# A change to a kernel

A Trainium2 kernel in raw Bass. Each change is traced through the code before it is run; then its result is given, and at the end why.

## The inputs

From the reference program:

~~~python
kernel_name = 'mk_gnn_preln_d2_gnn_r32_e38fb3'
~~~

The reference program's inputs, by name, type and shape:

~~~text
x: float32 [3125, 128]
src: int32 [103125]
dst: int32 [103125]
edge_type_8: int32 [103125]
L0_gnn_W_l1: float32 [128, 128]
L0_gnn_W_r1: float32 [128, 128]
L0_gnn_b1: float32 [128]
L0_gnn_W_l2: float32 [128, 128]
L0_gnn_W_r2: float32 [128, 128]
L0_gnn_b2: float32 [128]
L1_gnn_w1: float32 [8, 128, 128]
L1_gnn_sl1: float32 [128, 128]
L1_gnn_b1: float32 [128]
L1_gnn_w2: float32 [8, 128, 128]
L1_gnn_sl2: float32 [128, 128]
L1_gnn_b2: float32 [128]
~~~

## The kernel

This version passes the check below. Parts that the changes do not touch are left out, as marked.

~~~python
from contextlib import ExitStack
import concourse.bass as bass
from concourse import mybir
F32 = mybir.dt.float32
BF16 = mybir.dt.bfloat16
I32 = mybir.dt.int32
ALU = mybir.AluOpType
ACT = mybir.ActivationFunctionType
AX = mybir.AxisListType
P = 128
D = 128
NODES = 3125
NA, NB = 125, 25
EDGES = 103125
K = -(-EDGES // P)
TAIL = EDGES - (P - 1) * K
RELS = 8
GROUP = 31
SLOTS = 2
TURNS = K // (GROUP * SLOTS)
SUBS = [(0, 8), (8, 8), (16, 8), (24, 7)]
BLK = 5
BLKS = NB // BLK
HI, LO = 49, 64
CLASSES = NODES + 1
REC = 4
EMPTY_ROW = P * K
LN_EPS = 1e-5
NORM_EPS = 1e-12
CREDIT = SLOTS * GROUP
EDGE_CONSTS, CONSTS = 5, 14
N_WEIGHTS = 4 * 2 + 2 + 2
assert K == GROUP * SLOTS * TURNS and NA * NB == NODES and SUBS[-1][0] + SUBS[-1][1] == GROUP
class Steps:
    def __init__(self):
        self.base, self.here, self.i, self.per = 0, 0, None, 0
    def loop(self, i, per):
        self.base, self.here, self.i, self.per = self.base + self.here, 0, i, per
    def end_loop(self, turns):
        assert self.here == self.per, (self.here, self.per)
        self.base, self.here, self.i = self.base + turns * self.per, 0, None
    def next(self):
        self.here += 1
        return self.base + self.here if self.i is None else self.i * self.per + (self.base + self.here)
def build(nc, x, src, dst, edge_type_8, W_l1, W_r1, sb1, W_l2, W_r2, sb2, w1, sl1, rb1, w2, sl2, rb2, out):
    with ExitStack() as ctx:
        def sb(name, shape, dt=F32):
            return ctx.enter_context(nc.sbuf_tensor(name, shape, dt))
        def sem(name):
            return ctx.enter_context(nc.semaphore(name))
        def scratch(name, shape, dt=F32):
            return nc.dram_tensor(name, shape, dt).ap()
# ... lines 53 to 58 left out
        src_t = sb("src_t", [P, K], I32)
        dst_t = sb("dst_t", [P, K], I32)
        typ_t = sb("typ_t", [P, K], I32)
        prev_last = sb("prev_last", [P, 1], I32)
        dst_hi = sb("dst_hi", [P, K], I32)
        dst_lo = sb("dst_lo", [P, K], I32)
        rel_idx = sb("rel_idx", [P, K], I32)
        same = sb("same", [P, K])
        idx_ring = sb("idx_ring", [P, SLOTS, GROUP], I32)
        ring = sb("ring", [P, SLOTS, GROUP, D])
        spare = ring[:, 0, :, :].rearrange("p k d -> p (k d)")
# ... lines 70 to 74 left out
        ends = sb("ends", [NA, NB, D])
# ... lines 76 to 79 left out
        hit_w = sb("hit_w", [P, K * REC])
# ... lines 81 to 86 left out
        hot_hi = sb("hot_hi", [P, GROUP, HI], BF16)
        hot_lo = sb("hot_lo", [P, GROUP, LO], BF16)
# ... lines 89 to 91 left out
        ident = sb("ident", [P, P])
        ones = sb("ones", [P, P])
        upper = sb("upper", [HI, HI])
        hist = sb("hist", [HI, LO])
        cum = sb("cum", [HI, LO])
# ... lines 97 to 102 left out
        passes_last = sb("passes_last", [P, 1])
        passes_w = sb("passes_w", [P, P])
        passes_b = sb("passes_b", [P, P])
        scr1 = sb("scr1", [P, K])
        unsorted_p = sb("unsorted_p", [P, 2])
        unsorted_i = sb("unsorted_i", [1, 1], I32)
        carry_t = sb("carry_t", [P, P])
# ... lines 110 to 113 left out
        agg = sb("agg", [NA, BLK, D])
# ... lines 115 to 117 left out
        cen = sb("cen", [NA, BLK, D])
        h_t = sb("h_t", [NA, BLK, D])
        h_tr = sb("h_tr", [P, BLK, P])
        res = sb("res", [NA, BLK, D])
        st = sb("st", [NA, 4, BLK])
        eps_c = sb("eps_c", [NA, 1])
        xt_out = sb("xt_out", [NA, BLK, RELS * D])
        w_l = [None, sb("w_l1", [D, D]), sb("w_l2", [D, D])]
        w_self = [sb(f"w_self{t}", [D, D]) for t in range(4)]
        b_self = [sb(f"b_self{t}", [NA, D]) for t in range(4)]
        w_rel = [None, None, sb("w_rel2", [D, RELS, D]), sb("w_rel3", [D, RELS, D])]
        ps = ctx.enter_context(nc.psum_tensor("ps", [P, 8, 512], F32))
        flat = ps[:, :, :].rearrange("p b n -> p (b n)")
        ps_c = flat[:, 0:BLK * P].rearrange("p (j n) -> p j n", n=P)
        ps_t = flat[:, 1024:1024 + BLK * P].rearrange("p (j n) -> p j n", n=P)
        ps_o = flat[:, 2048:2048 + BLK * P].rearrange("p (j n) -> p j n", n=P)
        ps_xa, ps_xb = ps[:, 6, :], ps[:, 7, :]
        ps_hist = ps[0:HI, 6, 0:LO]
        ps_seen = flat[:, 0:CLASSES]
        ps_small = ps[:, 7, 0:8]
        edges_in = sem("edges_in")
# ... lines 139 to 157 left out
        records_in = sem("records_in")
        edges_sorted = sem("edges_sorted")
        idx_ready = sem("idx_ready")
        idx_staged = sem("idx_staged")
        group_begun = sem("group_begun")
        landed = [[sem(f"landed{s}{q}") for q in range(len(SUBS))] for s in range(SLOTS)]
        scan_done = sem("scan_done")
        stored = [sem(f"stored{s}") for s in range(SLOTS)]
        hot_ready = sem("hot_ready")
        hist_part = sem("hist_part")
        hist_added = sem("hist_added")
        base_ready = sem("base_ready")
        tot_ready = sem("tot_ready")
# ... lines 171 to 176 left out
        passes_bc = sem("passes_bc")
# ... lines 178 to 185 left out
        agg_ready = sem("agg_ready")
# ... lines 187 to 191 left out
        h_ready = sem("h_ready")
        h_t_full = sem("h_t_full")
        h_t_sb = sem("h_t_sb")
# ... lines 195 to 201 left out
        res_out = sem("res_out")
        def run_idx(l):
            return src_t if l < 2 else rel_idx
        def pipeline(eng, turn, steps=None, per=0):
            turn(0, None)
            with eng.Fori(0, BLKS - 1) as u:
                if steps:
                    steps.loop(u, per)
                turn(u + 1, u)
                if steps:
                    steps.end_loop(BLKS - 1)
            turn(None, BLKS - 1)
        def unsorted(eng):
            eng.wait_ge(check_int, 1)
            return eng.value_load(unsorted_i[:, :], min_val=0, max_val=P * K)
        block = ctx.enter_context(nc.Block())
        @block.sync
        def _(sp):
# ... lines 220 to 242 left out
            def store_runs(l, first=0, last=TURNS):
                rows = run_rows[l][0:P * K, :].rearrange("(p k) d -> p k d", k=K)
                with sp.Fori(first, last) as i:
                    for s in range(SLOTS):
                        for k0, kn in SUBS:
                            at = s * GROUP + k0
                            sp.wait_ge(scan_done, i * (SLOTS * GROUP) + (CREDIT + K * l + at + kn))
                            sp.dma_start(rows[:, bass.ds(i * (SLOTS * GROUP) + at, kn), :],
# ... lines 251 to 290 left out
                sp.wait_ge(table_out[t], 16 * BLKS + 1)
            sp.wait_ge(zero_out, 64)
            for s in range(SLOTS):
                sp.wait_ge(stored[s], 16 * len(SUBS) * TURNS * 4 + 1)
            for j in range(BLK):
                sp.wait_ge(xt_stored[j], 16 * BLKS * 2 + 1)
        @block.gpsimd
        def _(pool):
            made = Steps()
            def const(instruction):
                instruction.then_inc(consts_ready, 1)
                pool.wait_ge(consts_ready, made.next())
# ... lines 303 to 321 left out
                                     pattern=[[1, P]], channel_multiplier=-1))
            const(pool.affine_select(out=after_w[:, :], in_=ones[:, :], compare_op=ALU.is_ge, fill=0.0, base=0,
                                     pattern=[[-1, P]], channel_multiplier=1))
            assert made.here == CONSTS
            def gather_runs(l):
                with pool.Fori(0, TURNS) as i:
                    for s in range(SLOTS):
                        g = i * SLOTS + s
                        pool.wait_ge(idx_staged, g + (SLOTS * TURNS * l + 1))
                        pool.wait_ge(stored[s], i * (16 * len(SUBS)) + (16 * len(SUBS) * TURNS * l + 1))
                        pool.wait_ge(scan_done, g * GROUP + (CREDIT + K * l - GROUP + SUBS[0][1]))
                        pool.sem_inc(group_begun, 1)
                        for q, (k0, kn) in enumerate(SUBS):
                            for k in range(k0, k0 + kn):
                                pool.indirect_dma_start(
                                    out=ring[:, s, k, :], out_offset=None, in_=table[l],
                                    in_offset=bass.IndirectOffsetOnAxis(ap=idx_ring[:, s, k:k + 1], axis=0),
                                ).then_inc(landed[s][q], 16)
            def gather_ends(l):
                for s in range(SLOTS):
                    pool.wait_ge(stored[s], 16 * len(SUBS) * TURNS * (l + 1) + 1)
                if l == 0:
                    pool.wait_ge(zero_out, 64)
                    pool.wait_ge(idx_in, 16)
                else:
                    pool.wait_ge(agg_ready, BLKS * l + 1)
                for b in range(NB):
                    i, j = b // BLK, b % BLK
                    if i:
                        pool.wait_ge(end_row[j], 16 * (BLKS * l + i))
                    pool.indirect_dma_start(
                        out=ends[:, b, :], out_offset=None, in_=run_rows[l],
                        in_offset=bass.IndirectOffsetOnAxis(ap=end_idx[:, b:b + 1], axis=0),
                    ).then_inc(end_row[j], 16)
# ... lines 356 to 376 left out
        def _(act):
            def stage_idx(l):
                with act.Fori(0, TURNS) as i:
                    for s in range(SLOTS):
                        g = i * SLOTS + s
                        act.wait_ge(scan_done, g * GROUP + (K * l + CREDIT - GROUP))
                        act.copy(idx_ring[:, s, :], run_idx(l)[:, bass.ds(g * GROUP, GROUP)]).then_inc(idx_staged, 1)
            def blocks(t):
                per, base = {0: (1, 0), 1: (1, BLKS), 2: (2, 2 * BLKS)}.get(t, (0, 0))
                def copy_products(before, tiles):
                    for j in tiles:
                        m = before * BLK + (NB * (t - 2) + j)
                        act.wait_ge(xt_stored[j], before * 16 + (16 * BLKS * (t - 2) + 1))
                        for half, (full, copied) in enumerate(((xta_full, xta_sb), (xtb_full, xtb_sb))):
                            act.wait_ge(full, m + 1)
                            act.copy(xt_out[:, j, half * 512:half * 512 + 512],
                                     ps[0:NA, 6 + half, :]).then_inc(copied, 1)
                def root(k, r, layer_norm):
                    act.wait_ge(sq_ready, k * per + (base + r + 1))
                    if layer_norm:
                        act.activation(st[:, 2, :], st[:, 1, :], ACT.Sqrt, bias=eps_c[:, :],
                                       scale=1.0 / D).then_inc(root_ready, 1)
                    else:
                        act.activation(st[:, 2, :], st[:, 1, :], ACT.Sqrt).then_inc(root_ready, 1)
                def turn(k, before):
                    products = t >= 2 and before is not None
                    if products:
                        copy_products(before, (0,))
                    if k is not None and t in (1, 2):
                        act.wait_ge(agg_t_full, k + (BLKS * (t - 1) + 1))
                        act.copy(agg_t[:, :, 0:NA], ps_t[:, :, 0:NA]).then_inc(agg_t_sb, 1)
                    if products:
                        copy_products(before, (1, 2))
                    if k is not None and t in (0, 1, 2):
                        root(k, 0, t == 0)
                    if products:
                        copy_products(before, (3,))
                    if k is not None and t == 2:
                        root(k, 1, True)
                    if products:
                        copy_products(before, (4,))
                    if k is not None:
                        act.wait_ge(h_t_full, k + (BLKS * t + 2))
                        act.copy(h_tr[:, :, 0:NA], ps_t[:, :, 0:NA]).then_inc(h_t_sb, 1)
                pipeline(act, turn)
            act.wait_ge(consts_ready, CONSTS)
            blocks(0)
            with act.If(unsorted(act) != 0):
                act.wait_ge(edges_sorted, 1)
            act.wait_ge(edges_in, 16 * 7)
            stage_idx(0)
            blocks(1)
            stage_idx(1)
            blocks(2)
            act.wait_ge(idx_ready, 1)
            stage_idx(2)
            blocks(3)
            stage_idx(3)
        @block.tensor
        def _(pe):
            def count_before():
                chunks = [(c, min(512, CLASSES - c)) for c in range(0, CLASSES, 512)]
                def add(weights, start):
                    for c, width in chunks:
                        mm = pe.matmul(ps_seen[:, c:c + width], weights[:, :], hot[:, c:c + width],
                                       start=start, stop=True, skip_group_check=True)
                    return mm
                pe.wait_ge(sort_begun, 1)
                add(before_w, True).then_inc(seen_cleared, 1)
                with pe.Fori(0, K) as i:
                    pe.wait_ge(hot_made, i + 1)
                    add(before_w, False).then_inc(ranked, 1)
                    pe.wait_ge(rank_read, i + 1)
                    add(after_w, False).then_inc(counted, 1)
            def hist_groups():
                with pe.Fori(0, TURNS) as i:
                    for s in range(SLOTS):
                        g = i * SLOTS + s
                        pe.wait_ge(hot_ready, g * 2 + 2)
                        pe.wait_ge(hist_added, g + 1)
                        for k in range(GROUP):
                            mm = pe.matmul(ps_hist, hot_hi[:, k, :], hot_lo[:, k, :],
                                           start=(k == 0), stop=(k == GROUP - 1))
                        mm.then_inc(hist_part, 1)
                pe.wait_ge(tot_ready, 1)
                pe.matmul(ps_small[0:HI, 0:1], upper[:, :], cum[:, LO - 1:LO],
                          start=True, stop=True).then_inc(base_ready, 1)
            def carries(l):
                pe.wait_ge(last_copied, l + 1)
                pe.transpose(ps_t[:, 0, :], last_rows[:, :], ident[:, :]).then_inc(last_t, 1)
                pe.wait_ge(carry_scanned, l + 1)
                pe.transpose(ps_t[:, 1, :], carry_t[:, :], ident[:, :]).then_inc(carry_back, 1)
                pe.wait_ge(carry_split, l + 1)
# ... lines 470 to 527 left out
                count_before()
                pe.wait_ge(edges_sorted, 1)
            pe.wait_ge(passes_ready, 1)
            pe.matmul(ps_c[:, 0, :], passes_w[:, :], ident[:, :], start=True, stop=True).then_inc(passes_bc, 1)
            hist_groups()
            for t in range(1, 5):
                carries(t - 1)
                if t == 1:
                    pe.wait_ge(span_ready, 1)
                blocks(t)
        @block.vector
        def _(dve):
            v = Steps()
            def step(instruction):
                instruction.then_inc(vec, 1)
                dve.wait_ge(vec, v.next())
            def over(column):
                return column.unsqueeze(2).broadcast_to([NA, BLK, D])
            def blocks(t):
                op = ALU.max if t < 3 else ALU.add
                def turn(k, before):
                    roots = {0: (1, 0), 1: (1, BLKS), 2: (2, 2 * BLKS)}.get(t)
                    if k is not None:
                        tiles = bass.ds(k * BLK, BLK)
# ... lines 552 to 564 left out
                                          b_self[t][:, :].unsqueeze(1).broadcast_to([NA, BLK, D]),
                                          ALU.add).then_inc(self_sb, 1)
                        dve.wait_ge(self_sb, before + (BLKS * t + 2))
                    if k is None:
                        return
                    if t in (1, 2):
                        dve.wait_ge(prod_full, n)
                        step(dve.tensor_tensor(o_t[:, :, :], ps_o[0:NA, :, :], selfs, ALU.add))
                        step(dve.tensor_tensor(sq_t[:, :, :], o_t[:, :, :], o_t[:, :, :], ALU.mult))
                        dve.tensor_reduce(st[:, 1, :], sq_t[:, :, :], AX.X, ALU.add).then_inc(sq_ready, 1)
                        dve.wait_ge(root_ready, k * roots[0] + (roots[1] + 1))
                        step(dve.tensor_scalar(st[:, 3, :], st[:, 2, :], NORM_EPS, None, ALU.max))
# ... lines 577 to 611 left out
            def one_hots(g):
                dve.wait_ge(hist_part, g + 1)
                for hot, part, n in ((hot_hi, dst_hi, HI), (hot_lo, dst_lo, LO)):
                    dve.tensor_tensor(hot[:, :, :],
                                      part[:, bass.ds(g * GROUP, GROUP)].unsqueeze(2).broadcast_to([P, GROUP, n]),
                                      iota_f[:, 0:n].unsqueeze(1).broadcast_to([P, GROUP, n]),
                                      ALU.is_equal).then_inc(hot_ready, 1)
            def scan_group(l, i, s):
                g = i * SLOTS + s
                for q, (k0, kn) in enumerate(SUBS):
                    dve.wait_ge(landed[s][q], i * (16 * kn) + 16 * kn * (TURNS * l + 1))
                    for k in range(k0, k0 + kn):
                        before = ring[:, s, k - 1, :] if k else ring[:, 1 - s, GROUP - 1, :]
                        at = g * GROUP + k
                        dve.wait_ge(scan_done, at + (CREDIT + K * l))
                        dve.scalar_tensor_tensor(out=ring[:, s, k, :], in0=before,
                                                 scalar=same[:, bass.ds(at, 1)], in1=ring[:, s, k, :],
                                                 op0=ALU.mult, op1=ALU.max if l < 2 else ALU.add).then_inc(scan_done, 1)
            def scan_runs(l, first, last):
                with dve.Fori(first, last) as i:
                    for s in range(SLOTS):
                        scan_group(l, i, s)
            def keep_last(l):
                dve.wait_ge(scan_done, CREDIT + K * (l + 1))
                dve.tensor_copy(last_rows[:, :], ring[:, SLOTS - 1, GROUP - 1, :]).then_inc(last_copied, 1)
            def count_groups(g):
                for c in (g * 2, g * 2 + 1):
                    one_hots(c)
                    dve.wait_ge(hist_part, c + 2)
                    dve.tensor_tensor(hist[:, :], hist[:, :], ps_hist, ALU.add).then_inc(hist_added, 1)
                    dve.wait_ge(hist_added, c + 2)
            def scan_first_layer():
                half = TURNS // 2
                assert TURNS == 2 * half + 1 and SLOTS == 2
                with dve.Fori(0, half) as i:
                    for s in range(SLOTS):
                        count_groups(i * SLOTS + s)
                        scan_group(0, i, s)
                count_groups(half * SLOTS)
                node_bounds()
                scan_group(0, half, 0)
                scan_group(0, half, 1)
                spans()
                scan_runs(0, half + 1, TURNS)
            def node_bounds():
                step(dve.tensor_tensor_scan(cum[:, :], ones[0:HI, 0:LO], hist[:, :], 0.0, ALU.mult, ALU.add))
                dve.sem_inc(tot_ready, 1)
                dve.wait_ge(base_ready, 1)
                step(dve.tensor_copy(hist_base[:, :], ps_small[0:HI, 0:1]))
                step(dve.tensor_scalar(cum[:, :], cum[:, :], hist_base[:, :], -1.0, ALU.add, ALU.add))
                step(dve.scalar_tensor_tensor(out=hist_tmp[:, :], in0=cum[:, :], scalar=1.0, in1=hist[:, :],
                                              op0=ALU.add, op1=ALU.subtract))
                step(dve.tensor_scalar(hist_new[:, :], cum[:, :], -1.0, float(EMPTY_ROW), ALU.mult, ALU.add))
                step(dve.scalar_tensor_tensor(out=hist_new[:, :], in0=hist[:, :], scalar=0.0, in1=hist_new[:, :],
                                              op0=ALU.is_equal, op1=ALU.mult))
                dve.tensor_tensor(hist_idx[:, :], hist_new[:, :], cum[:, :], ALU.add).then_inc(bounds_ready, 1)
            def spans():
                dve.wait_ge(bounds_in, 32)
                step(dve.tensor_scalar(hit, end_b, hi_edge[:, :], None, ALU.is_lt))
                step(dve.scalar_tensor_tensor(out=hit, in0=end_b, scalar=lo_edge[:, :], in1=hit,
                                              op0=ALU.is_ge, op1=ALU.mult))
                dve.scalar_tensor_tensor(out=span[:, :, :].rearrange("p b a -> p a b"),
                                         in0=start_b.rearrange("p (a b) -> p a b", b=NB),
                                         scalar=lo_edge[:, :],
                                         in1=hit.rearrange("p (a b) -> p a b", b=NB),
                                         op0=ALU.is_lt, op1=ALU.mult).then_inc(span_ready, 1)
            def carries(l):
                dve.wait_ge(last_t, l + 1)
                dve.tensor_tensor_scan(carry_t[:, 1:P], passes_b[:, 0:P - 1], ps_t[:, 0, 0:P - 1], 0.0,
                                       ALU.mult, ALU.max if l < 2 else ALU.add).then_inc(carry_scanned, 1)
                dve.wait_ge(carry_back, l + 1)
                step(dve.tensor_copy(carry_parts[:, 0, :], ps_t[:, 1, :]))
                step(dve.tensor_tensor(carry[:, :], ps_t[:, 1, :], carry_parts[:, 0, :], ALU.subtract))
                step(dve.tensor_copy(carry_parts[:, 1, :], carry[:, :]))
                step(dve.tensor_tensor(carry_r[:, :], carry[:, :], carry_parts[:, 1, :], ALU.subtract))
                dve.tensor_copy(carry_parts[:, 2, :], carry_r[:, :]).then_inc(carry_split, 1)
# ... lines 688 to 729 left out
                         hist_added, counted, record_free, self_sb, *stored, *xt_stored):
                dve.sem_inc(free, 1)
            dve.sem_inc(scan_done, CREDIT)
            step(dve.memset(ring[:, SLOTS - 1, GROUP - 1, :], 0.0))
            step(dve.memset(hist[:, :], 0.0))
            step(dve.memset(carry_t[:, 0:1], 0.0))
            step(dve.memset(same[:, 0:1], 0.0))
            step(dve.memset(record[:, :], 0))
            blocks(0)
            dve.wait_ge(consts_ready, CONSTS)
            dve.wait_ge(edges_in, 16 * 7)
            step(dve.tensor_tensor(scr1[:, 0:K - 1], dst_t[:, 1:K], dst_t[:, 0:K - 1], ALU.is_lt))
            step(dve.tensor_reduce(unsorted_p[:, 0:1], scr1[:, 0:K - 1], AX.X, ALU.add))
            step(dve.tensor_tensor(unsorted_p[:, 1:2], dst_t[:, 0:1], prev_last[:, :], ALU.is_lt))
            dve.tensor_tensor(unsorted_p[:, 0:1], unsorted_p[:, 0:1], unsorted_p[:, 1:2], ALU.add).then_inc(unsorted_ready, 1)
            dve.wait_ge(check_sum, 1)
            dve.tensor_copy(unsorted_i[:, :], ps_small[0:1, 0:1]).then_inc(check_int, 1)
            with dve.If(unsorted(dve) != 0):
                sort_edges()
            step(dve.tensor_tensor(same[:, 1:K], dst_t[:, 1:K], dst_t[:, 0:K - 1], ALU.is_equal))
            step(dve.tensor_scalar(dst_hi[:, :], dst_t[:, :], 6, None, ALU.logical_shift_right))
            step(dve.tensor_scalar(dst_lo[:, :], dst_t[:, :], LO - 1, None, ALU.bitwise_and))
            dve.scalar_tensor_tensor(out=rel_idx[:, :], in0=src_t[:, :], scalar=float(RELS), in1=typ_t[:, :],
                                     op0=ALU.mult, op1=ALU.add).then_inc(idx_ready, 1)
            step(dve.tensor_tensor(passes[:, :], dst_t[:, 0:1], prev_last[:, :], ALU.is_equal))
            step(dve.tensor_copy(passes_last[:, :], dst_t[:, K - 1:K]))
            step(dve.scalar_tensor_tensor(out=passes[:, :], in0=dst_t[:, 0:1], scalar=passes_last[:, :],
                                          in1=passes[:, :], op0=ALU.is_equal, op1=ALU.mult))
            dve.tensor_scalar(passes_w[:, :], ones[:, :], passes[:, :], None, ALU.mult).then_inc(passes_ready, 1)
            dve.wait_ge(passes_bc, 1)
            step(dve.tensor_copy(passes_b[:, :], ps_c[:, 0, :]))
            for l in range(4):
                if l == 0:
                    scan_first_layer()
                else:
                    scan_runs(l, 0, TURNS)
                keep_last(l)
                carries(l)
                blocks(l + 1)
INPUTS = ["x", "src", "dst", "edge_type_8", "L0_gnn_W_l1", "L0_gnn_W_r1", "L0_gnn_b1", "L0_gnn_W_l2", "L0_gnn_W_r2",
          "L0_gnn_b2", "L1_gnn_w1", "L1_gnn_sl1", "L1_gnn_b1", "L1_gnn_w2", "L1_gnn_sl2", "L1_gnn_b2"]
def kernel(**inputs):
# ... lines 772 to 776 left out
    for name in INPUTS:
        a = np.ascontiguousarray(inputs[name])
        arrays[f"in_{name}"] = a
        args.append(nc.dram_tensor(f"in_{name}", a.shape, mybir.dt.from_np(a.dtype), kind="ExternalInput").ap())
    out = nc.dram_tensor("out", (NODES, D), F32, kind="ExternalOutput").ap()
# ... lines 782 to 784 left out
~~~

## The check

Each version is built for the chip and then run in the instruction-level simulator with its race detector on. The run must end, and the outputs must be finite and agree with the reference within bounds. A version can fail by a data race, a semaphore race, a deadlock, NaN or inf, wrong values, a read of memory that it has not written, or a refusal by the build. The simulator fills memory that was never written with NaN and refuses most reads of bytes that still belong to an earlier tile. The race detector takes semaphore waits and drains, with what follows from them, as order. Queue order serves between TensorE's matmuls and transposes, except in the row-tile case below; on another engine it does not order a compute instruction's write after an earlier compute instruction's read, whatever the distance. It also counts as data races, when nothing orders them, two engines on one PSUM bank and 32-partition quadrant, reads included; two matmuls from different row tiles of one tiling mode into one bank and quadrant; and two Pool instructions in which different Q7 cores both read or both write the same 16 partitions, the cores being counted from each operand's start partition. A wait on an engine's compute instruction covers its earlier compute instructions. Most reads of SBUF or PSUM bytes last written under another tensor's name are refused, padding included.

## Change 1, to the kernel above

~~~diff
--- before.py
+++ after.py
@@ -18,7 +18,14 @@
 GROUP = 31
 SLOTS = 2
 TURNS = K // (GROUP * SLOTS)
-SUBS = [(0, 8), (8, 8), (16, 8), (24, 7)]
+PE_STEPS = 6
+BANK_STEPS = 4
+PE_FIRST = GROUP - PE_STEPS
+LANDS = {"max": [(0, 4), (4, 4), (8, 4), (12, 4), (16, 4), (20, 5)], "sum": [(0, 8), (8, 8), (16, 8), (24, 7)]}
+STORES = {"max": [(0, 8), (8, 8), (16, 9), (25, 6)], "sum": [(0, 8), (8, 8), (16, 8), (24, 7)]}
+KIND = ["max", "max", "sum", "sum"]
+GROUPS = K // GROUP
+HALF = TURNS // 2
 BLK = 5
 BLKS = NB // BLK
 HI, LO = 49, 64
@@ -28,9 +35,10 @@
 LN_EPS = 1e-5
 NORM_EPS = 1e-12
 CREDIT = SLOTS * GROUP
-EDGE_CONSTS, CONSTS = 5, 14
+N_STORES = 4
+EDGE_CONSTS, CONSTS = 5, 16
 N_WEIGHTS = 4 * 2 + 2 + 2
-assert K == GROUP * SLOTS * TURNS and NA * NB == NODES and SUBS[-1][0] + SUBS[-1][1] == GROUP
+assert K == GROUP * SLOTS * TURNS and NA * NB == NODES and GROUPS == TURNS * SLOTS and TURNS == 2 * HALF + 1
 class Steps:
     def __init__(self):
         self.base, self.here, self.i, self.per = 0, 0, None, 0
@@ -63,7 +71,7 @@
         dst_hi = sb("dst_hi", [P, K], I32)
         dst_lo = sb("dst_lo", [P, K], I32)
         rel_idx = sb("rel_idx", [P, K], I32)
-        same = sb("same", [P, K])
+        same = typ_t[:, :].bitcast(F32)
         idx_ring = sb("idx_ring", [P, SLOTS, GROUP], I32)
         ring = sb("ring", [P, SLOTS, GROUP, D])
         spare = ring[:, 0, :, :].rearrange("p k d -> p (k d)")
@@ -103,7 +111,6 @@
         passes_last = sb("passes_last", [P, 1])
         passes_w = sb("passes_w", [P, P])
         passes_b = sb("passes_b", [P, P])
-        scr1 = sb("scr1", [P, K])
         unsorted_p = sb("unsorted_p", [P, 2])
         unsorted_i = sb("unsorted_i", [1, 1], I32)
         carry_t = sb("carry_t", [P, P])
@@ -118,10 +125,18 @@
         cen = sb("cen", [NA, BLK, D])
         h_t = sb("h_t", [NA, BLK, D])
         h_tr = sb("h_tr", [P, BLK, P])
-        res = sb("res", [NA, BLK, D])
+        res = cen
         st = sb("st", [NA, 4, BLK])
+        xt_out = sb("xt_out", [NA, BLK, RELS * D])
+        h_parts = xt_out[:, :, :].rearrange("p j c -> p (j c)").bitcast(BF16)[:, 0:NB * 3 * D] \
+            .rearrange("p (b c d) -> p b c d", b=NB, c=3)
+        src_hot = ends[:, :, :].rearrange("p b d -> p (b d)").bitcast(BF16) \
+            .rearrange("p (o b e) -> p o b e", o=2, b=NB)
+        tile_no = sb("tile_no", [NA, NB, P], BF16)
+        lane_base = sb("lane_base", [NA, 1])
+        src_off = sb("src_off", [NA, PE_STEPS, P], BF16)
+        src_cols = sb("src_cols", [P, SLOTS, PE_STEPS])
         eps_c = sb("eps_c", [NA, 1])
-        xt_out = sb("xt_out", [NA, BLK, RELS * D])
         w_l = [None, sb("w_l1", [D, D]), sb("w_l2", [D, D])]
         w_self = [sb(f"w_self{t}", [D, D]) for t in range(4)]
         b_self = [sb(f"b_self{t}", [NA, D]) for t in range(4)]
@@ -132,6 +147,10 @@
         ps_t = flat[:, 1024:1024 + BLK * P].rearrange("p (j n) -> p j n", n=P)
         ps_o = flat[:, 2048:2048 + BLK * P].rearrange("p (j n) -> p j n", n=P)
         ps_xa, ps_xb = ps[:, 6, :], ps[:, 7, :]
+        ps_rows = [flat[:, 1024 * s:1024 * s + PE_STEPS * P].rearrange("p (m d) -> p m d", m=PE_STEPS)
+                   for s in range(SLOTS)]
+        ps_src = flat[0:NA, 2048:2048 + PE_STEPS * P].rearrange("p (m e) -> p m e", m=PE_STEPS)
+        ps_passes = ps[:, 6, 0:P]
         ps_hist = ps[0:HI, 6, 0:LO]
         ps_seen = flat[:, 0:CLASSES]
         ps_small = ps[:, 7, 0:8]
@@ -158,9 +177,18 @@
         records_in = sem("records_in")
         edges_sorted = sem("edges_sorted")
         idx_ready = sem("idx_ready")
+        act_begun = sem("act_begun")
         idx_staged = sem("idx_staged")
         group_begun = sem("group_begun")
-        landed = [[sem(f"landed{s}{q}") for q in range(len(SUBS))] for s in range(SLOTS)]
+        landed = {kind: [[sem(f"landed_{kind}{s}{q}") for q in range(len(parts))] for s in range(SLOTS)]
+                  for kind, parts in LANDS.items()}
+        part0, part1, part2 = sem("part0"), sem("part1"), sem("part2")
+        rest_ready = sem("rest_ready")
+        src_staged = sem("src_staged")
+        src_spread = sem("src_spread")
+        off_ready = sem("off_ready")
+        src_hot_made = sem("src_hot_made")
+        rows_fetched = sem("rows_fetched")
         scan_done = sem("scan_done")
         stored = [sem(f"stored{s}") for s in range(SLOTS)]
         hot_ready = sem("hot_ready")
@@ -202,6 +230,8 @@
         res_out = sem("res_out")
         def run_idx(l):
             return src_t if l < 2 else rel_idx
+        def rest(t):
+            return (agg if t == 0 else cen)[:, :, :]
         def pipeline(eng, turn, steps=None, per=0):
             turn(0, None)
             with eng.Fori(0, BLKS - 1) as u:
@@ -244,7 +274,7 @@
                 rows = run_rows[l][0:P * K, :].rearrange("(p k) d -> p k d", k=K)
                 with sp.Fori(first, last) as i:
                     for s in range(SLOTS):
-                        for k0, kn in SUBS:
+                        for k0, kn in STORES[KIND[l]]:
                             at = s * GROUP + k0
                             sp.wait_ge(scan_done, i * (SLOTS * GROUP) + (CREDIT + K * l + at + kn))
                             sp.dma_start(rows[:, bass.ds(i * (SLOTS * GROUP) + at, kn), :],
@@ -291,7 +321,7 @@
                 sp.wait_ge(table_out[t], 16 * BLKS + 1)
             sp.wait_ge(zero_out, 64)
             for s in range(SLOTS):
-                sp.wait_ge(stored[s], 16 * len(SUBS) * TURNS * 4 + 1)
+                sp.wait_ge(stored[s], 16 * N_STORES * TURNS * 4 + 1)
             for j in range(BLK):
                 sp.wait_ge(xt_stored[j], 16 * BLKS * 2 + 1)
         @block.gpsimd
@@ -322,24 +352,28 @@
                                      pattern=[[1, P]], channel_multiplier=-1))
             const(pool.affine_select(out=after_w[:, :], in_=ones[:, :], compare_op=ALU.is_ge, fill=0.0, base=0,
                                      pattern=[[-1, P]], channel_multiplier=1))
+            const(pool.iota(tile_no[:, :, :], pattern=[[1, NB], [0, P]], base=0, channel_multiplier=0,
+                            allow_small_or_imprecise_dtypes=True))
+            const(pool.iota(lane_base[:, :], pattern=[[0, 1]], base=0, channel_multiplier=-NB,
+                            allow_small_or_imprecise_dtypes=True))
             assert made.here == CONSTS
             def gather_runs(l):
                 with pool.Fori(0, TURNS) as i:
                     for s in range(SLOTS):
                         g = i * SLOTS + s
                         pool.wait_ge(idx_staged, g + (SLOTS * TURNS * l + 1))
-                        pool.wait_ge(stored[s], i * (16 * len(SUBS)) + (16 * len(SUBS) * TURNS * l + 1))
-                        pool.wait_ge(scan_done, g * GROUP + (CREDIT + K * l - GROUP + SUBS[0][1]))
+                        pool.wait_ge(stored[s], i * (16 * N_STORES) + (16 * N_STORES * TURNS * l + 1))
+                        pool.wait_ge(scan_done, g * GROUP + (CREDIT + K * l - GROUP + 4))
                         pool.sem_inc(group_begun, 1)
-                        for q, (k0, kn) in enumerate(SUBS):
+                        for q, (k0, kn) in enumerate(LANDS[KIND[l]]):
                             for k in range(k0, k0 + kn):
                                 pool.indirect_dma_start(
                                     out=ring[:, s, k, :], out_offset=None, in_=table[l],
                                     in_offset=bass.IndirectOffsetOnAxis(ap=idx_ring[:, s, k:k + 1], axis=0),
-                                ).then_inc(landed[s][q], 16)
+                                ).then_inc(landed[KIND[l]][s][q], 16)
             def gather_ends(l):
                 for s in range(SLOTS):
-                    pool.wait_ge(stored[s], 16 * len(SUBS) * TURNS * (l + 1) + 1)
+                    pool.wait_ge(stored[s], 16 * N_STORES * TURNS * (l + 1) + 1)
                 if l == 0:
                     pool.wait_ge(zero_out, 64)
                     pool.wait_ge(idx_in, 16)
@@ -381,6 +415,17 @@
                         g = i * SLOTS + s
                         act.wait_ge(scan_done, g * GROUP + (K * l + CREDIT - GROUP))
                         act.copy(idx_ring[:, s, :], run_idx(l)[:, bass.ds(g * GROUP, GROUP)]).then_inc(idx_staged, 1)
+            def stage_src(l):
+                with act.Fori(0, TURNS) as i:
+                    for s in range(SLOTS):
+                        g = i * SLOTS + s
+                        act.wait_ge(scan_done, g * GROUP + (K * l + CREDIT - GROUP))
+                        act.copy(idx_ring[:, s, :], src_t[:, bass.ds(g * GROUP, GROUP)]).then_inc(idx_staged, 1)
+                        act.copy(src_cols[:, s, :],
+                                 src_t[:, bass.ds(g * GROUP + PE_FIRST, PE_STEPS)]).then_inc(src_staged, 1)
+                        act.wait_ge(src_spread, g + (GROUPS * l + 1))
+                        act.wait_ge(src_hot_made, g * PE_STEPS + (GROUPS * PE_STEPS * l + 1))
+                        act.activation(src_off[:, :, :], ps_src, ACT.Identity, bias=lane_base[:, :]).then_inc(off_ready, 1)
             def blocks(t):
                 per, base = {0: (1, 0), 1: (1, BLKS), 2: (2, 2 * BLKS)}.get(t, (0, 0))
                 def copy_products(before, tiles):
@@ -400,6 +445,10 @@
                         act.activation(st[:, 2, :], st[:, 1, :], ACT.Sqrt).then_inc(root_ready, 1)
                 def turn(k, before):
                     products = t >= 2 and before is not None
+                    if t < 2 and before is not None:
+                        act.wait_ge(rest_ready, before + (BLKS * t + 1))
+                        act.sem_inc(act_begun, 1)
+                        act.copy(h_parts[:, bass.ds(before * BLK, BLK), 1, :], rest(t)).then_inc(part1, 1)
                     if products:
                         copy_products(before, (0,))
                     if k is not None and t in (1, 2):
@@ -418,15 +467,19 @@
                     if k is not None:
                         act.wait_ge(h_t_full, k + (BLKS * t + 2))
                         act.copy(h_tr[:, :, 0:NA], ps_t[:, :, 0:NA]).then_inc(h_t_sb, 1)
+                        if t < 2:
+                            act.wait_ge(h_ready, k + (BLKS * t + 1))
+                            act.sem_inc(act_begun, 1)
+                            act.copy(h_parts[:, bass.ds(k * BLK, BLK), 0, :], h_t[:, :, :]).then_inc(part0, 1)
                 pipeline(act, turn)
             act.wait_ge(consts_ready, CONSTS)
             blocks(0)
             with act.If(unsorted(act) != 0):
                 act.wait_ge(edges_sorted, 1)
             act.wait_ge(edges_in, 16 * 7)
-            stage_idx(0)
+            stage_src(0)
             blocks(1)
-            stage_idx(1)
+            stage_src(1)
             blocks(2)
             act.wait_ge(idx_ready, 1)
             stage_idx(2)
@@ -448,19 +501,56 @@
                     add(before_w, False).then_inc(ranked, 1)
                     pe.wait_ge(rank_read, i + 1)
                     add(after_w, False).then_inc(counted, 1)
-            def hist_groups():
-                with pe.Fori(0, TURNS) as i:
+            def count_group(c):
+                pe.wait_ge(hot_ready, c * 2 + 2)
+                pe.wait_ge(hist_added, c + 1)
+                for k in range(GROUP):
+                    mm = pe.matmul(ps_hist, hot_hi[:, k, :], hot_lo[:, k, :],
+                                   start=(k == 0), stop=(k == GROUP - 1))
+                mm.then_inc(hist_part, 1)
+            def spread_sources(l, g, s):
+                pe.wait_ge(src_staged, g + (GROUPS * l + 1))
+                pe.wait_ge(off_ready, g + (GROUPS * l + 1))
+                for m in range(PE_STEPS):
+                    mm = pe.matmul(ps_src[:, m, :], src_cols[:, s, m:m + 1].broadcast_to([P, NA]), ident[:, :],
+                                   start=True, stop=True)
+                mm.then_inc(src_spread, 1)
+            def fetch_group(l, i, s, more, counts=False):
+                g = i * SLOTS + s
+                for m in range(PE_STEPS):
+                    if m == PE_STEPS - 1 and more:
+                        spread_sources(l, g + 1, 1 - s)
+                    n = g * PE_STEPS + (GROUPS * PE_STEPS * l + m)
+                    pe.wait_ge(src_hot_made, n + 2)
+                    pe.wait_ge(scan_done, g * GROUP + (K * l + CREDIT - GROUP))
+                    for b in range(NB):
+                        for part in range(3):
+                            mm = pe.matmul(ps_rows[s][:, m, :], src_hot[:, m % 2, b, :], h_parts[:, b, part, :],
+                                           start=(b == 0 and part == 0), stop=(b == NB - 1 and part == 2))
+                    mm.then_inc(rows_fetched, 1)
+                    if counts and m == 2:
+                        count_group(g * 2)
+                    if counts and m == 4:
+                        count_group(g * 2 + 1)
+            def fetch(l):
+                pe.wait_ge(part2, BLKS * (l + 1))
+                pe.wait_ge(self_sb, BLKS * (l + 1) + 1)
+                pe.wait_ge(h_t_sb, BLKS * (l + 1))
+                spread_sources(l, 0, 0)
+                if l == 0:
+                    with pe.Fori(0, HALF) as i:
+                        for s in range(SLOTS):
+                            fetch_group(l, i, s, True, counts=True)
+                    fetch_group(l, HALF, 0, True, counts=True)
+                    pe.wait_ge(tot_ready, 1)
+                    pe.matmul(ps_small[0:HI, 0:1], upper[:, :], cum[:, LO - 1:LO],
+                              start=True, stop=True).then_inc(base_ready, 1)
+                    fetch_group(l, HALF, 1, True)
+                with pe.Fori(HALF + 1 if l == 0 else 0, TURNS - 1) as i:
                     for s in range(SLOTS):
-                        g = i * SLOTS + s
-                        pe.wait_ge(hot_ready, g * 2 + 2)
-                        pe.wait_ge(hist_added, g + 1)
-                        for k in range(GROUP):
-                            mm = pe.matmul(ps_hist, hot_hi[:, k, :], hot_lo[:, k, :],
-                                           start=(k == 0), stop=(k == GROUP - 1))
-                        mm.then_inc(hist_part, 1)
-                pe.wait_ge(tot_ready, 1)
-                pe.matmul(ps_small[0:HI, 0:1], upper[:, :], cum[:, LO - 1:LO],
-                          start=True, stop=True).then_inc(base_ready, 1)
+                        fetch_group(l, i, s, True)
+                for s in range(SLOTS):
+                    fetch_group(l, TURNS - 1, s, s < SLOTS - 1)
             def carries(l):
                 pe.wait_ge(last_copied, l + 1)
                 pe.transpose(ps_t[:, 0, :], last_rows[:, :], ident[:, :]).then_inc(last_t, 1)
@@ -528,13 +618,15 @@
                 count_before()
                 pe.wait_ge(edges_sorted, 1)
             pe.wait_ge(passes_ready, 1)
-            pe.matmul(ps_c[:, 0, :], passes_w[:, :], ident[:, :], start=True, stop=True).then_inc(passes_bc, 1)
-            hist_groups()
+            pe.matmul(ps_passes, passes_w[:, :], ident[:, :], start=True, stop=True).then_inc(passes_bc, 1)
+            fetch(0)
             for t in range(1, 5):
                 carries(t - 1)
                 if t == 1:
                     pe.wait_ge(span_ready, 1)
                 blocks(t)
+                if t == 1:
+                    fetch(1)
         @block.vector
         def _(dve):
             v = Steps()
@@ -545,6 +637,12 @@
                 return column.unsqueeze(2).broadcast_to([NA, BLK, D])
             def blocks(t):
                 op = ALU.max if t < 3 else ALU.add
+                def third_part(t, before):
+                    dve.wait_ge(part1, before + (BLKS * t + 1))
+                    parts = bass.ds(before * BLK, BLK)
+                    dve.tensor_tensor(h_parts[:, parts, 2, :], rest(t), h_parts[:, parts, 1, :],
+                                      ALU.subtract).then_inc(part2, 1)
+                    dve.wait_ge(part2, before + (BLKS * t + 1))
                 def turn(k, before):
                     roots = {0: (1, 0), 1: (1, BLKS), 2: (2, 2 * BLKS)}.get(t)
                     if k is not None:
@@ -565,11 +663,22 @@
                                           b_self[t][:, :].unsqueeze(1).broadcast_to([NA, BLK, D]),
                                           ALU.add).then_inc(self_sb, 1)
                         dve.wait_ge(self_sb, before + (BLKS * t + 2))
+                    if before is not None and t < 2:
+                        dve.wait_ge(part0, before + (BLKS * t + 1))
+                        dve.tensor_tensor(rest(t), h_t[:, :, :], h_parts[:, bass.ds(before * BLK, BLK), 0, :],
+                                          ALU.subtract).then_inc(rest_ready, 1)
+                        dve.wait_ge(rest_ready, before + (BLKS * t + 1))
+                    if before is not None and t == 0:
+                        third_part(t, before)
                     if k is None:
+                        if t == 1:
+                            third_part(t, before)
                         return
                     if t in (1, 2):
                         dve.wait_ge(prod_full, n)
                         step(dve.tensor_tensor(o_t[:, :, :], ps_o[0:NA, :, :], selfs, ALU.add))
+                        if t == 1 and before is not None:
+                            third_part(t, before)
                         step(dve.tensor_tensor(sq_t[:, :, :], o_t[:, :, :], o_t[:, :, :], ALU.mult))
                         dve.tensor_reduce(st[:, 1, :], sq_t[:, :, :], AX.X, ALU.add).then_inc(sq_ready, 1)
                         dve.wait_ge(root_ready, k * roots[0] + (roots[1] + 1))
@@ -616,43 +725,77 @@
                                       part[:, bass.ds(g * GROUP, GROUP)].unsqueeze(2).broadcast_to([P, GROUP, n]),
                                       iota_f[:, 0:n].unsqueeze(1).broadcast_to([P, GROUP, n]),
                                       ALU.is_equal).then_inc(hot_ready, 1)
-            def scan_group(l, i, s):
+            def scan_steps(l, g, s, k0, kn):
+                for k in range(k0, k0 + kn):
+                    before = ring[:, s, k - 1, :] if k else ring[:, 1 - s, GROUP - 1, :]
+                    row = ps_rows[s][:, k - PE_FIRST, :] if l < 2 and k >= PE_FIRST else ring[:, s, k, :]
+                    if l < 2 and k >= PE_FIRST:
+                        m = min(BANK_STEPS, PE_STEPS) if k - PE_FIRST < BANK_STEPS else PE_STEPS
+                        dve.wait_ge(rows_fetched, g * PE_STEPS + (GROUPS * PE_STEPS * l + m + 2))
+                    at = g * GROUP + k
+                    dve.wait_ge(scan_done, at + (CREDIT + K * l))
+                    dve.scalar_tensor_tensor(out=ring[:, s, k, :], in0=before, scalar=same[:, bass.ds(at, 1)],
+                                             in1=row, op0=ALU.mult,
+                                             op1=ALU.max if l < 2 else ALU.add).then_inc(scan_done, 1)
+            def scan_landed(l, i, s, q):
+                kind = KIND[l]
+                k0, kn = LANDS[kind][q]
+                dve.wait_ge(landed[kind][s][q], i * (16 * kn) + 16 * kn * (TURNS * (l % 2) + 1))
+                scan_steps(l, i * SLOTS + s, s, k0, kn)
+            def hot_sources(l, g, m):
+                n = g * PE_STEPS + (GROUPS * PE_STEPS * l + m)
+                dve.wait_ge(off_ready, g + (GROUPS * l + 2))
+                dve.wait_ge(rows_fetched, n + 1)
+                dve.tensor_tensor(src_hot[:, m % 2, :, :],
+                                  src_off[:, m, :].unsqueeze(1).broadcast_to([NA, NB, P]), tile_no[:, :, :],
+                                  ALU.is_equal).then_inc(src_hot_made, 1)
+            def add_histogram(c):
+                dve.wait_ge(hist_part, c + 2)
+                dve.tensor_tensor(hist[:, :], hist[:, :], ps_hist, ALU.add).then_inc(hist_added, 1)
+                dve.wait_ge(hist_added, c + 2)
+            def scan_max_group(l, i, s, more, counts=False):
                 g = i * SLOTS + s
-                for q, (k0, kn) in enumerate(SUBS):
-                    dve.wait_ge(landed[s][q], i * (16 * kn) + 16 * kn * (TURNS * l + 1))
-                    for k in range(k0, k0 + kn):
-                        before = ring[:, s, k - 1, :] if k else ring[:, 1 - s, GROUP - 1, :]
-                        at = g * GROUP + k
-                        dve.wait_ge(scan_done, at + (CREDIT + K * l))
-                        dve.scalar_tensor_tensor(out=ring[:, s, k, :], in0=before,
-                                                 scalar=same[:, bass.ds(at, 1)], in1=ring[:, s, k, :],
-                                                 op0=ALU.mult, op1=ALU.max if l < 2 else ALU.add).then_inc(scan_done, 1)
-            def scan_runs(l, first, last):
-                with dve.Fori(first, last) as i:
+                for q in range(len(LANDS["max"])):
+                    scan_landed(l, i, s, q)
+                    m = q + 2
+                    if m < PE_STEPS:
+                        hot_sources(l, g, m)
+                    elif more:
+                        hot_sources(l, g + 1, m - PE_STEPS)
+                    if counts and q == 0:
+                        one_hots(g * 2)
+                    if counts and q == 2:
+                        add_histogram(g * 2)
+                        one_hots(g * 2 + 1)
+                if counts:
+                    add_histogram(g * 2 + 1)
+                scan_steps(l, g, s, PE_FIRST, PE_STEPS)
+            def scan_max(l):
+                if l:
+                    dve.wait_ge(agg_ready, BLKS * l + 1)
+                hot_sources(l, 0, 0)
+                hot_sources(l, 0, 1)
+                if l == 0:
+                    with dve.Fori(0, HALF) as i:
+                        for s in range(SLOTS):
+                            scan_max_group(l, i, s, True, counts=True)
+                    scan_max_group(l, HALF, 0, True, counts=True)
+                    node_bounds()
+                    scan_max_group(l, HALF, 1, True)
+                    spans()
+                with dve.Fori(HALF + 1 if l == 0 else 0, TURNS - 1) as i:
                     for s in range(SLOTS):
-                        scan_group(l, i, s)
+                        scan_max_group(l, i, s, True)
+                for s in range(SLOTS):
+                    scan_max_group(l, TURNS - 1, s, s < SLOTS - 1)
+            def scan_sum(l):
+                with dve.Fori(0, TURNS) as i:
+                    for s in range(SLOTS):
+                        for q in range(len(LANDS["sum"])):
+                            scan_landed(l, i, s, q)
             def keep_last(l):
                 dve.wait_ge(scan_done, CREDIT + K * (l + 1))
                 dve.tensor_copy(last_rows[:, :], ring[:, SLOTS - 1, GROUP - 1, :]).then_inc(last_copied, 1)
-            def count_groups(g):
-                for c in (g * 2, g * 2 + 1):
-                    one_hots(c)
-                    dve.wait_ge(hist_part, c + 2)
-                    dve.tensor_tensor(hist[:, :], hist[:, :], ps_hist, ALU.add).then_inc(hist_added, 1)
-                    dve.wait_ge(hist_added, c + 2)
-            def scan_first_layer():
-                half = TURNS // 2
-                assert TURNS == 2 * half + 1 and SLOTS == 2
-                with dve.Fori(0, half) as i:
-                    for s in range(SLOTS):
-                        count_groups(i * SLOTS + s)
-                        scan_group(0, i, s)
-                count_groups(half * SLOTS)
-                node_bounds()
-                scan_group(0, half, 0)
-                scan_group(0, half, 1)
-                spans()
-                scan_runs(0, half + 1, TURNS)
             def node_bounds():
                 step(dve.tensor_tensor_scan(cum[:, :], ones[0:HI, 0:LO], hist[:, :], 0.0, ALU.mult, ALU.add))
                 dve.sem_inc(tot_ready, 1)
@@ -730,39 +873,43 @@
                          hist_added, counted, record_free, self_sb, *stored, *xt_stored):
                 dve.sem_inc(free, 1)
             dve.sem_inc(scan_done, CREDIT)
+            dve.sem_inc(off_ready, 1)
+            dve.sem_inc(src_hot_made, 1)
+            dve.sem_inc(rows_fetched, 2)
             step(dve.memset(ring[:, SLOTS - 1, GROUP - 1, :], 0.0))
             step(dve.memset(hist[:, :], 0.0))
             step(dve.memset(carry_t[:, 0:1], 0.0))
-            step(dve.memset(same[:, 0:1], 0.0))
             step(dve.memset(record[:, :], 0))
             blocks(0)
             dve.wait_ge(consts_ready, CONSTS)
             dve.wait_ge(edges_in, 16 * 7)
-            step(dve.tensor_tensor(scr1[:, 0:K - 1], dst_t[:, 1:K], dst_t[:, 0:K - 1], ALU.is_lt))
-            step(dve.tensor_reduce(unsorted_p[:, 0:1], scr1[:, 0:K - 1], AX.X, ALU.add))
+            step(dve.tensor_tensor(hit_w[:, 0:K - 1], dst_t[:, 1:K], dst_t[:, 0:K - 1], ALU.is_lt))
+            step(dve.tensor_reduce(unsorted_p[:, 0:1], hit_w[:, 0:K - 1], AX.X, ALU.add))
             step(dve.tensor_tensor(unsorted_p[:, 1:2], dst_t[:, 0:1], prev_last[:, :], ALU.is_lt))
             dve.tensor_tensor(unsorted_p[:, 0:1], unsorted_p[:, 0:1], unsorted_p[:, 1:2], ALU.add).then_inc(unsorted_ready, 1)
             dve.wait_ge(check_sum, 1)
             dve.tensor_copy(unsorted_i[:, :], ps_small[0:1, 0:1]).then_inc(check_int, 1)
             with dve.If(unsorted(dve) != 0):
                 sort_edges()
+            dve.scalar_tensor_tensor(out=rel_idx[:, :], in0=src_t[:, :], scalar=float(RELS), in1=typ_t[:, :],
+                                     op0=ALU.mult, op1=ALU.add).then_inc(idx_ready, 1)
+            dve.wait_ge(idx_ready, 1)
+            step(dve.memset(same[:, 0:1], 0.0))
             step(dve.tensor_tensor(same[:, 1:K], dst_t[:, 1:K], dst_t[:, 0:K - 1], ALU.is_equal))
             step(dve.tensor_scalar(dst_hi[:, :], dst_t[:, :], 6, None, ALU.logical_shift_right))
             step(dve.tensor_scalar(dst_lo[:, :], dst_t[:, :], LO - 1, None, ALU.bitwise_and))
-            dve.scalar_tensor_tensor(out=rel_idx[:, :], in0=src_t[:, :], scalar=float(RELS), in1=typ_t[:, :],
-                                     op0=ALU.mult, op1=ALU.add).then_inc(idx_ready, 1)
             step(dve.tensor_tensor(passes[:, :], dst_t[:, 0:1], prev_last[:, :], ALU.is_equal))
             step(dve.tensor_copy(passes_last[:, :], dst_t[:, K - 1:K]))
             step(dve.scalar_tensor_tensor(out=passes[:, :], in0=dst_t[:, 0:1], scalar=passes_last[:, :],
                                           in1=passes[:, :], op0=ALU.is_equal, op1=ALU.mult))
             dve.tensor_scalar(passes_w[:, :], ones[:, :], passes[:, :], None, ALU.mult).then_inc(passes_ready, 1)
             dve.wait_ge(passes_bc, 1)
-            step(dve.tensor_copy(passes_b[:, :], ps_c[:, 0, :]))
+            step(dve.tensor_copy(passes_b[:, :], ps_passes))
             for l in range(4):
-                if l == 0:
-                    scan_first_layer()
+                if l < 2:
+                    scan_max(l)
                 else:
-                    scan_runs(l, 0, TURNS)
+                    scan_sum(l)
                 keep_last(l)
                 carries(l)
                 blocks(l + 1)
~~~

### Trace

1. Hunks in order.
 - Constants: `LANDS`, `STORES`, `KIND`, `PE_STEPS=6`, `PE_FIRST=25`, `GROUPS`, `HALF`, `N_STORES`, `CONSTS` 14→16.
 - SBUF: `same` becomes a view of `typ_t`, `scr1` goes, and `res` becomes `cen`. `h_parts` views `xt_out` and `src_hot` views `ends`. `tile_no`, `lane_base`, `src_off` and `src_cols` are new.
 - PSUM: `ps_rows`, `ps_src` and `ps_passes`.
 - Semaphores: `landed` per kind, the part semaphores and the source and row semaphores.
 - Sync and Pool: store parts, counts, two constants, gathers of 25 steps in max layers.
 - Scalar: `stage_src`, parts 0 and 1. Tensor: `spread_sources`, `fetch_group`, interleaved counting. Vector: parts 2, `hot_sources`, `scan_max`, credits, the `same` reorder.

2. Sizes. K = 806, TURNS = 13, GROUPS = 26, HALF = 6, so 13 = 2·6+1 holds. Max landings cover 20+5 = 25 = `PE_FIRST`. Max stores cover 8+8+9+6 = 31 in four parts, and sum stores also have four. SBUF growth is 6400+1536+48+4 bytes, against 3224+3224+2560 removed, so it shrinks.

3. Do the views fit? `h_parts` needs 25·3·128·2 = 19200 bytes of the 20480 in `xt_out`. `src_hot` needs 2·25·128·2 = 12800, exactly `ends`. Both stay under the original tensor's name.

4. `same` over `typ_t`: the last shown int read is `rel_idx`, which increments `idx_ready`. `dve.wait_ge(idx_ready, 1)` precedes the memset of column 0 and the write of 1:K. All 806 columns are written before the scan. `sort_edges` is left out, but it sits before these lines in program order. `hit_w[:, 0:K-1]` has 3224 columns, enough to replace `scr1`.

5. Is the split exact and ordered? Scalar copies `h_t` to part 0 after `h_ready`. Vector waits `part0`, writes `rest`, and increments `rest_ready`. Scalar writes part 1, and `third_part` waits `part1` and writes part 2. Three bf16 pieces carry fp32's 24 bits. At t = 0 `rest` is `agg`; at t = 1 it is `cen`, whose LayerNorm use belongs to the turns with a layer-norm root (0 and 2). The rewrite of `rest` in the next turn comes after `third_part`'s own waits.

6. Can the t = 1 turn lock? Scalar's first act in turn k is `wait_ge(rest_ready, before + 6)`. Vector gives that before `wait_ge(prod_full, n)`, so Scalar reaches `agg_t_full` and the product can run. Scalar has copied part 1 before it waits `sq_ready`, and Vector calls `third_part` before producing `sq_ready`. The last turn's `third_part` is in the `k is None` branch; Scalar's turn there copies part 1 too. No cycle appears.

7. Source spread. `src_cols` broadcast against `ident` gives source e on all 125 rows. Adding `lane_base` = -25p leaves 0..24 only where p = src // 25. bf16 is exact there, and rounding of larger magnitudes never falls into 0..24. `spans` orders nodes as `(a b)` with b = NB, the same p·25+b layout. The one-hot then equals `tile_no` in exactly one row and block.

8. Semaphore arithmetic, first trip (l = 0, g = 0).
 - Scalar waits `scan_done` 31 against a credit of 62, stages, and sets `src_staged` 1.
 - Tensor passes `off_ready` ≥ 1 on the credit and spreads. Scalar then passes `src_hot_made` ≥ 1 and makes `off_ready` 2.
 - `hot_sources(0,0,0)` needs `off_ready` 2 and `rows_fetched` 1 (credit 2). m = 1 needs 2. Tensor's m = 0 needs `src_hot_made` 2, which is one made plus credit.
 - For general n, the hot write waits for n-1 fetches, so n-2, the previous user of that half, is finished.

9. Middle trip, boundary from g to g+1. At m = 5 Tensor spreads g+1 before its own fetch. That needs scans through g-1 only. Scalar's overwrite of `src_off` waits `src_hot_made` (g+1)·6+1, reached at q = 3. At q = 4 Vector waits the new `off_ready` and m = 0..4 fetched; at q = 5 it needs all six. Tensor's m = 5 needs only the hot made at q = 3. This progresses.

10. Counting inside it: `one_hots(2g)` follows the q = 0 hot. Tensor counts after m = 2, and the add at q = 2 waits `hist_part` 2g+2. `one_hots(2g+1)` comes next, is counted after m = 4, before the spread, and is added after q = 5. Groups g = 0..12 give all 26 counts. After (6,0) Vector raises `tot_ready` and Tensor answers with `base_ready`; both lists then run (6,1), 7..11 and 12. The order agrees.

11. Last trip: g = 25 has `more` false on both sides, so 156 hots and 156 fetches per layer. Layer 1 starts at `src_hot_made` 157, `off_ready` 27, `rows_fetched` 158, matching its offsets.

12. PSUM banks: `ps_rows` use banks 0-1 and 2-3, `ps_src` banks 4-5, histogram and `ps_passes` bank 6, `ps_small` bank 7. Would Vector read a bank being written? Steps 25..28 wait for four fetches and 29..30 for six, so each bank is full first. Tensor refills slot s only after `scan_done` covers group g-2. `start` clears bits of earlier slices in a bank, but by the Trainium skill's PSUM page only bits are cleared, not data, and those groups are closed.

13. Entry to `fetch(0)`: `part2` 5, `self_sb` 6 and `h_t_sb` 5 cover readers of `ps_t` and `ps_o`. `ps_passes` is copied under `step` before any `hot_ready`. After the fetch, `last_copied` covers Vector's reads, and Scalar's last `off_ready` was awaited by Vector.

14. Ring: gathers write k < 25 and Vector writes 25..30. Are the earlier stores of 25..30 finished? Pool waits all four stores before gathering, and Vector waits those landings. The lowered `+ 4` still covers step 0 of group g-1, the reader of `ring[s,30]`. Sum layers count landings with `l % 2`, correct for separate semaphores.

15. `src_hot` against `ends`: Pool's end gathers follow all stores, hence all scans and fetches. Layer 1 hots wait `agg_ready` 6, the level Pool's own layer 1 gather requires. `xt_out` is rewritten at t = 2 after `xta_full`, which Tensor issues after `fetch(1)`. A new t = 1 part 0 waits `h_t_full`, also behind `fetch(0)`.

16. `res = cen`: the writes of `res` and the `res_out` waits are left out (turn). No printed line shows a conflict.

17. Operands: each scan step has one PSUM tensor input, as the Trainium skill's PSUM page requires. Pool's iotas write SBUF. Matmul outputs stay within a bank.

18. Weighing: no fault is established. The riskiest new access is the Vector read of `ps_rows` beside Tensor writes, closed by `dve.wait_ge(rows_fetched, ...)` with `m` rounded to the bank, and by Tensor's `scan_done` wait. The residue is the unseen use of `res` and of neighbours of `ends`. The forecast is a pass.

Verdict before the run: it passes the check (chance of passing: 82 in 100).

### Result

The version passed the check.

## Why change 1 passed

A near version failed with a data race:

~~~text
PsumBankConflict: PSUM bank conflict (core 0): DVE READ(ps) and the earlier PE WRITE(ps) both use PSUM bank 1, partitions 0-31, and nothing orders them: the earlier instruction is PE instruction #696 and engine DVE is only synchronized with PE instructions through #576.
Prior Instruction I-3328 :  PE Matmult out=[dt.float32@ps_set+896:[[4096, 128], [1, 128]]] in=[dt.bfloat16@xt_out_set+5632:[[10240, 125], [1, 128]], dt.bfloat16@ends_set+4992:[[6400, 125], [1, 128]]] start_tensor_calc=False stop_tensor_calc=False tile_size=(128, 128) tile_position=(0, 0) 
[cut]
~~~

From that version to this one:

~~~diff
--- before.py
+++ after.py
@@ -20,4 +20,5 @@
 TURNS = K // (GROUP * SLOTS)
 PE_STEPS = 6
+BANK_STEPS = 4
 PE_FIRST = GROUP - PE_STEPS
 LANDS = {"max": [(0, 4), (4, 4), (8, 4), (12, 4), (16, 4), (20, 5)], "sum": [(0, 8), (8, 8), (16, 8), (24, 7)]}
@@ -147,7 +148,8 @@
         ps_o = flat[:, 2048:2048 + BLK * P].rearrange("p (j n) -> p j n", n=P)
         ps_xa, ps_xb = ps[:, 6, :], ps[:, 7, :]
-        ps_rows = flat[:, 0:SLOTS * PE_STEPS * P].rearrange("p (s m d) -> p s m d", s=SLOTS, m=PE_STEPS)
-        ps_src = flat[0:NA, 1536:1536 + PE_STEPS * P].rearrange("p (m e) -> p m e", m=PE_STEPS)
-        ps_passes = ps[:, 5, 0:P]
+        ps_rows = [flat[:, 1024 * s:1024 * s + PE_STEPS * P].rearrange("p (m d) -> p m d", m=PE_STEPS)
+                   for s in range(SLOTS)]
+        ps_src = flat[0:NA, 2048:2048 + PE_STEPS * P].rearrange("p (m e) -> p m e", m=PE_STEPS)
+        ps_passes = ps[:, 6, 0:P]
         ps_hist = ps[0:HI, 6, 0:LO]
         ps_seen = flat[:, 0:CLASSES]
@@ -521,8 +523,8 @@
                     n = g * PE_STEPS + (GROUPS * PE_STEPS * l + m)
                     pe.wait_ge(src_hot_made, n + 2)
-                    pe.wait_ge(scan_done, g * GROUP + (K * l + CREDIT - SLOTS * GROUP + PE_FIRST + m + 1))
+                    pe.wait_ge(scan_done, g * GROUP + (K * l + CREDIT - GROUP))
                     for b in range(NB):
                         for part in range(3):
-                            mm = pe.matmul(ps_rows[:, s, m, :], src_hot[:, m % 2, b, :], h_parts[:, b, part, :],
+                            mm = pe.matmul(ps_rows[s][:, m, :], src_hot[:, m % 2, b, :], h_parts[:, b, part, :],
                                            start=(b == 0 and part == 0), stop=(b == NB - 1 and part == 2))
                     mm.then_inc(rows_fetched, 1)
@@ -727,7 +729,8 @@
                 for k in range(k0, k0 + kn):
                     before = ring[:, s, k - 1, :] if k else ring[:, 1 - s, GROUP - 1, :]
-                    row = ps_rows[:, s, k - PE_FIRST, :] if l < 2 and k >= PE_FIRST else ring[:, s, k, :]
+                    row = ps_rows[s][:, k - PE_FIRST, :] if l < 2 and k >= PE_FIRST else ring[:, s, k, :]
                     if l < 2 and k >= PE_FIRST:
-                        dve.wait_ge(rows_fetched, g * PE_STEPS + (GROUPS * PE_STEPS * l + k - PE_FIRST + 3))
+                        m = min(BANK_STEPS, PE_STEPS) if k - PE_FIRST < BANK_STEPS else PE_STEPS
+                        dve.wait_ge(rows_fetched, g * PE_STEPS + (GROUPS * PE_STEPS * l + m + 2))
                     at = g * GROUP + k
                     dve.wait_ge(scan_done, at + (CREDIT + K * l))
~~~

The change is most fragile where Vector reads fetched rows straight from PSUM while Tensor fetches ahead. A bank holds 512 fp32, so four 128-wide rows. `ps_rows` starts slot 0 at 0 (banks 0-1) and slot 1 at 1024 (banks 2-3). Vector waits for 4 fetches before steps 25..28 and for all 6 before 29..30, so the bank it reads is complete. Tensor's `scan_done` wait of `g * GROUP + (K * l + CREDIT - GROUP)` means every scan through group g-2, the slot's last user, has ended.

The near version packed both slots at 768 elements each. Its bank 1 held rows 4, 5 of slot 0 and rows 0, 1 of slot 1, and its waits counted single rows. The message's write at `ps_set+896` is slot 1, row 1. With 75 matmuls a fetch, #576 to #696 is 120 = 75 + 45, and the operand offsets also give the 45th matmul (block 14, part 2). So the reader was likely at a last row of slot 0, with the next slot's second fetch running in the same bank. Different addresses do not help: the checker counts two engines on one bank and quadrant, and the Trainium skill's PSUM page says such accesses collide on the chip.

The trace in hindsight. The forecast was right. Step 12 decided it: it names the banks, rounds Vector's wait to full banks and reads Tensor's `scan_done` wait as covering group g-2, all of which recount. Two steps are false in their words. Step 4 gives `hit_w[:, 0:K-1]` 3224 columns: that is the width of `hit_w`, and the slice has K-1 = 805, so it still fits. Step 17: "each scan step has one PSUM tensor input"; only steps 25..30 of layers 0 and 1 have one, the others read `ring` in SBUF. The semaphore counts of steps 8 to 11 (156 fetches, then 157, 27 and 158) agree with the code. Step 16 rested on left-out lines, as did part of step 5 on who else uses `cen`; the pass settles those doubts for the checker.

To carry over. When Vector starts reading matmul results from PSUM while Tensor fetches ahead, lay the slots out in whole banks and check that each wait covers every row sharing the bank, since order per row or address is not enough.
